# A change to a kernel

A Trainium2 kernel in raw Bass. Each change is traced through the code before it is run; then its result is given, and at the end why.

## The inputs

From the reference program:

~~~python
kernel_name = 'mk_adj_preln_d4_adj_r2_c3cbf2'
~~~

The reference program's inputs, by name, type and shape:

~~~text
x: float32 [64, 128, 256]
adj: float32 [128, 128]
L0_gnn_Wq: float32 [256, 256]
L0_gnn_Wk: float32 [256, 256]
L0_gnn_Wv: float32 [256, 256]
L1_gnn_W: float32 [256, 256]
L1_gnn_a: float32 [512, 1]
L1_gnn_beta: float32 [1]
L2_gnn_weight: float32 [256, 256]
L2_gnn_bias: float32 [256]
L3_gnn_Wq: float32 [256, 256]
L3_gnn_bq: float32 [256]
L3_gnn_Wk: float32 [256, 256]
L3_gnn_bk: float32 [256]
L3_gnn_Wv: float32 [256, 256]
L3_gnn_bv: float32 [256]
L3_gnn_Wo: float32 [256, 256]
L3_gnn_bo: float32 [256]
~~~

## The kernel

This version passes the check below. Parts that the changes do not touch are left out, as marked.

~~~python
from contextlib import ExitStack
import numpy as np
import concourse.bass as bass
from concourse import mybir
F32 = mybir.dt.float32
F32R = mybir.dt.float32r
ALU = mybir.AluOpType
ACT = mybir.ActivationFunctionType
AX_X = mybir.AxisListType.X
def gnn_stack_kernel(nc, x, adj, w):
    GRAPHS, N, D = x.shape
    PAIRS = GRAPHS // 2
    C = D // 128
    HEADS = 8
    HD = D // HEADS
    R = 128 // HD
# ... lines 17 to 20 left out
    assert N == 128 and C == 2 and HD == 32 and GRAPHS % 2 == 0
    with ExitStack() as ctx:
# ... lines 23 to 26 left out
        bank = [ctx.enter_context(nc.psum_tensor(f"bank{i}", [128, 512], F32)) for i in range(8)]
        xs = sb("xs", [128, GRAPHS, D])
        ident = sb("ident", [128, 128])
        ones = sb("ones", [128, 128])
        adj_sb = sb("adj_sb", [128, N])
# ... lines 32 to 34 left out
        wa2 = sb("wa2", [128, C, N])
        beta = sb("beta", [128, 1])
        nadjT = sb("nadjT", [128, N])
        w2 = [sb(f"w2_{k}", [128, C, D], F32R) for k in range(2)]
        rows = sb("rows", [128, 3, D])
        mbias = sb("mbias", [128, N])
        wq3 = [sb(f"wq3_{k}", [128, C, D], F32R) for k in range(2)]
        wk3 = [sb(f"wk3_{k}", [128, C, D], F32R) for k in range(2)]
# ... lines 43 to 55 left out
        hT = sb("hT", [128, C, 2, N])
        hTs = [sb(f"hTs{k}", [128, C, 2, N], F32R) for k in range(2)]
        yTs = [[sb(f"yTs{b}{k}", [128, C, 2, N], F32R) for k in range(2)] for b in range(2)]
        tT = sb("tT", [128, C, 2, N])
        val = sb("val", [128, 2, D + 1])
        val1 = sb("val1", [128, 2, D + 1])
        relm = sb("relm", [128, 2, N])
        relsq = sb("relsq", [128, 2, N])
        norm2 = sb("norm2", [128, 2])
        rnorm = sb("rnorm", [128, 2])
        wide = [sb(f"wide{g}", [128, HEADS, N]) for g in range(2)]
        prob = [sb(f"prob{g}", [128, HEADS, N]) for g in range(2)]
        probT = sb("probT", [128, HEADS, N])
        qT = sb("qT", [128, C, 2, N])
        kT = sb("kT", [128, C, 2, N])
        small = sb("small", [128, 64])
        oTs = [sb(f"oTs{k}", [128, 2, C, N], F32R) for k in range(2)]
        adj_pair = adj_sb[:, :].unsqueeze(1).to_broadcast([128, 2, N])
        mbias_pair = mbias[:, :].unsqueeze(1).to_broadcast([128, 2, N])
        def x_of(p, g):
            return xs[:, bass.ds(2 * p + g, 1), :].rearrange("p a d -> p (a d)")
        def x_pair(p):
            return xs[:, bass.ds(2 * p, 2), :]
        def since(n):
            return max(n, 0) if isinstance(n, int) else n
# ... lines 81 to 105 left out
        def transposes(pe_ps):
            for c in range(C):
                for g in range(2):
                    ins = nc.tensor.transpose(pe_ps[:, c * 2 * N + g * N:c * 2 * N + (g + 1) * N],
                                              xn[:, g, c * 128:(c + 1) * 128], ident[:, :])
# ... lines 111 to 116 left out
        t_done, tT_ready, v_done, v_ready = sem("l0_t_done"), sem("l0_tT_ready"), sem("l0_v_done"), sem("l0_v_ready")
# ... lines 118 to 121 left out
        out_done, x_done, dstep = sem("l0_out_done"), sem("l0_x_done"), sem("l0_dve_step")
# ... lines 123 to 131 left out
        with ExitStack() as cctx:
# ... lines 133 to 137 left out
            adjn = tmp("adjn", [128, N])
# ... lines 139 to 143 left out
            with nc.Block() as block:
# ... lines 145 to 157 left out
                def _(pool):
                    nc.gpsimd.memset(mhalf[:, :], -0.5).then_inc(c_mhalf, 1)
                    nc.gpsimd.memset(ident[:, :], 0.0).then_inc(c_zeros, 1)
                    nc.gpsimd.memset(ones[:, :], 1.0).then_inc(c_ones, 1)
                    pool.wait_ge(c_zeros, 1)
                    nc.gpsimd.affine_select(out=ident[:, :], in_=ident[:, :], compare_op=ALU.not_equal, fill=1.0,
# ... lines 164 to 171 left out
                def _(pe):
# ... lines 173 to 182 left out
                    for ps, src in ((WV, wv0), (W1, w1)):
                        for c in range(C):
                            for e in range(C):
                                ins = nc.tensor.transpose(ps[:, c * D + e * 128:c * D + (e + 1) * 128],
                                                          src[:, e, c * 128:(c + 1) * 128], ident[:, :])
                        ins.then_inc(turned, 1)
                    pe.wait_ge(adjn_ready, 1)
                    nc.tensor.transpose(AT[:, 0:N], adjn[:, :], ident[:, :]).then_inc(adjT_done, 1)
# ... lines 191 to 197 left out
                def _(dve):
# ... lines 199 to 234 left out
                    nc.vector.tensor_scalar(nadjT[:, :], AT[:, 0:N], deg[:, 3:4], None, ALU.mult)
                    for k, parts in enumerate((w2, wq3, wk3, wv3, wo3)):
# ... lines 237 to 248 left out
                def _(act):
# ... lines 250 to 258 left out
                    nc.scalar.copy(m_qk[0][:, :, :], as_chunks(MM)).then_inc(c_high, 1)
# ... lines 260 to 262 left out
                    nc.scalar.copy(wv0T[0][:, :, :], as_chunks(WV)).then_inc(c_high, 1)
                    act.wait_ge(low_ready, 1)
                    nc.scalar.activation(hT_flat, HT[:, :], ACT.Relu).then_inc(hT_ready, 1)
                    for k, parts in enumerate((w2, wq3, wk3, wv3, wo3)):
                        act.wait_ge(raw_loaded[k], 16)
                        nc.scalar.copy(parts[0][:, :, :], raw[k][:, :, :]).then_inc(c_high, 1)
# ... lines 269 to 280 left out
        def gather_nodes(pe, ps, p, src, xn_ready):
            pe.wait_ge(xn_ready, p + 1)
            for c in range(C):
                for g in range(2):
                    ins = nc.tensor.matmul(ps[:, (2 * c + g) * N:(2 * c + g + 1) * N],
# ... lines 286 to 292 left out
        def split_product(ps, lhsT, rhs):
            terms = [(a, b, c) for c in range(C) for a, b in PARTS]
            for n, (a, b, c) in enumerate(terms):
                ins = nc.tensor.matmul(ps, lhsT(a, c), rhs(b, c), start=(n == 0), stop=(n == len(terms) - 1))
            return ins
        def node_split_product(ps_g, weight, g):
            return split_product(ps_g, lambda k, c: hTs[k][:, c, g, :], lambda k, c: weight[k][:, c, :])
        def feature_product(ps, weight):
            for m in range(C):
                ins = split_product(ps[:, m * 2 * N:(m + 1) * 2 * N],
                                    lambda k, c: weight[k][:, c, m * 128:(m + 1) * 128],
                                    lambda k, c: hTs[k][:, c, :, :].rearrange("p g n -> p (g n)"))
            return ins
        HT, TT, VV, RR, NO, OO = bank[0:6]
        with nc.Block() as block:
            @block.sync
            def _(sp):
                sp.dma_start(xs[:, 2 * FIRST:2 * FIRST + 2, :],
                             x[2 * FIRST:2 * FIRST + 2, :, :].rearrange("g n d -> n g d")).then_inc(x_loaded, 16)
                with sp.Fori(FIRST + 1, PAIRS) as p:
                    sp.wait_ge(x_loaded, 16 * (p - FIRST))
                    sp.dma_start(x_pair(p), x[bass.ds(2 * p, 2), :, :].rearrange("g n d -> n g d")).then_inc(x_loaded, 16)
            @block.tensor
            def _(pe):
                def turn(p):
                    pe.wait_ge(xn_ready, p + 1)
                    pe.wait_ge(hT_ready, since(p))
                    transposes(HT).then_inc(tr_done, 1)
                def t_product(p):
                    pe.wait_ge(low_ready, p + 1)
                    feature_product(TT, m_qk).then_inc(t_done, 1)
                def values(p):
                    pe.wait_ge(v_ready, since(p))
                    for g in range(2):
                        ins = node_split_product(VV[:, g * D:(g + 1) * D], wv0T, g)
                    ins.then_inc(v_done, 1)
                def relation(p):
# ... lines 330 to 332 left out
                    for g in range(2):
                        for c in range(C):
                            ins = nc.tensor.matmul(RR[:, g * N:(g + 1) * N], hT[:, c, g, :], tT[:, c, g, :],
                                                   start=(c == 0), stop=(c == C - 1))
                    ins.then_inc(rel_done, 1)
                def outputs(p):
                    pe.wait_ge(relsq_ready, p + 1)
                    pe.wait_ge(x_done, since(p))
                    for g in range(2):
                        nc.tensor.matmul(NO[:, g:g + 1], relsq[:, g, :], ones[:, 0:1], start=True, stop=True)
                    pe.wait_ge(v_ready, p + 1)
# ... lines 344 to 347 left out
                turn(1)
                values(0)
                relation(0)
                def step(p):
                    t_product(p)
                    turn(p + 1)
                    values(p)
                    relation(p)
                    outputs(p - 1)
# ... lines 357 to 360 left out
                values(PAIRS - 1)
                relation(PAIRS - 1)
                outputs(PAIRS - 2)
                pe.wait_ge(l1_xn_ready, 1)
                transposes(HT).then_inc(l1_tr_done, 1)
                outputs(PAIRS - 1)
            @block.scalar
            def _(act):
# ... lines 369 to 376 left out
                def copy_t(p):
                    act.wait_ge(t_done, p + 1)
                    nc.scalar.copy(tT[:, :, :, :].rearrange("p c g n -> p (c g n)"), TT[:, :]).then_inc(tT_ready, 1)
                def copy_v(p):
                    act.wait_ge(v_done, p + 1)
                    act.wait_ge(out_done, since(p))
                    nc.scalar.copy(val[:, :, 0:D], VV[:, :].rearrange("p (g n) -> p g n", g=2)).then_inc(v_ready, 1)
# ... lines 384 to 398 left out
                nc.scalar.copy(hT_flat, HT[:, :]).then_inc(l1_hT_ready, 1)
# ... lines 400 to 420 left out
            def _(dve):
# ... lines 422 to 436 left out
                def mask(p):
                    dve.wait_ge(rel_done, p + 1)
                    dve.wait_ge(out_done, since(p))
                    nc.vector.tensor_tensor(relm[:, :, :], RR[:, 0:2 * N].rearrange("p (g n) -> p g n", g=2),
# ... lines 441 to 444 left out
                def update(p):
# ... lines 446 to 449 left out
                    ins.then_inc(x_done, 1)
# ... lines 451 to 474 left out
                dve.wait_ge(x_done, PAIRS)
# ... lines 476 to 478 left out
        prob_ready, pt_done, pt_ready, att_done = sem("l1_prob_ready"), sem("l1_pt_done"), sem("l1_pt_ready"), sem("l1_att_done")
        rinv_ready, bh_ready, u_ready, umin_ready = sem("l1_rinv_ready"), sem("l1_bh_ready"), sem("l1_u_ready"), sem("l1_umin_ready")
        eu_ready, elu_ready, x_done = sem("l1_eu_ready"), sem("l1_elu_ready"), sem("l1_x_done")
        leaky_ready = sem("l1_leaky_ready")
        stats_ready, rstd_ready, shift_ready = l1_stats_ready, l1_rstd_ready, l1_shift_ready
        HT, HG, PT, EE, UU = bank[0], (bank[1], bank[2]), bank[3], bank[4], bank[5]
# ... lines 485 to 488 left out
        eu = prob[0][:, 0:4, :].rearrange("p a n -> p (a n)")
        elu = prob[0][:, 4:8, :].rearrange("p a n -> p (a n)")
        e_sb, em, p1, p1T = (prob[1][:, 2 * k:2 * k + 2, :] for k in range(4))
        el = tT[:, 1, :, :]
        nmax, rsum, rinv = small[:, 0:2], small[:, 2:4], small[:, 4:6]
        with nc.Block() as block:
            @block.tensor
            def _(pe):
                def turn(p):
                    pe.wait_ge(xn_ready, p + 1)
                    transposes(HT).then_inc(tr_done, 1)
# ... lines 500 to 505 left out
                def turn_prob(p):
                    pe.wait_ge(prob_ready, p + 1)
                    pe.wait_ge(pt_ready, since(p))
                    for g in range(2):
                        ins = nc.tensor.transpose(PT[:, g * N:(g + 1) * N], p1[:, g, :], ident[:, :])
                    ins.then_inc(pt_done, 1)
                def spread(p):
                    pe.wait_ge(e_ready, since(p))
                    for c in range(C):
                        ins = nc.tensor.matmul(EE[:, 0:2 * N], wa2[:, c, :], hT[:, c, :, :].rearrange("p g n -> p (g n)"),
                                               start=(c == 0), stop=(c == C - 1))
                    ins.then_inc(e_done, 1)
                def attend(p, b):
                    pe.wait_ge(pt_ready, p + 1)
# ... lines 520 to 523 left out
                def step(p, b, first=False, last=False):
                    product(p)
                    if not first:
                        turn_prob(p - 1)
                    spread(p)
                    if not last:
                        turn(p + 1)
                    else:
                        gather_nodes(pe, HT, 0, xn, l2_xn_ready).then_inc(l2_yt_done, 1)
                    if not first:
                        attend(p - 1, 1 - b)
                step(0, 0, first=True)
# ... lines 536 to 540 left out
                step(PAIRS - 1, 1, last=True)
                turn_prob(PAIRS - 1)
                attend(PAIRS - 1, 1)
            @block.scalar
            def _(act):
# ... lines 546 to 548 left out
                def copy_hT(p):
                    act.wait_ge(tr_done, p + 1)
                    act.wait_ge(e_done, since(p))
                    nc.scalar.copy(hT_flat, HT[:, :]).then_inc(hT_ready, 1)
                def copy_h(p, b):
# ... lines 554 to 556 left out
                    for g in range(2):
                        ins = nc.scalar.copy(valb[b][:, g, :], HG[g][:, 0:D + 1])
                    ins.then_inc(val_ready, 1)
                def add_s1(p, b):
# ... lines 561 to 563 left out
                    for g in range(2):
                        ins = nc.scalar.activation(e_sb[:, g, :], EE[:, g * N:(g + 1) * N], ACT.Identity,
                                                   bias=valb[b][:, g, D:D + 1])
                    ins.then_inc(e_ready, 1)
                def softmax_exp(p):
                    act.wait_ge(nmax_ready, p + 1)
                    act.wait_ge(pt_done, since(p))
# ... lines 571 to 574 left out
                    ins.then_inc(prob_ready, 1)
                def copy_pT(p):
                    act.wait_ge(pt_done, p + 1)
                    act.wait_ge(att_done, since(p))
                    nc.scalar.copy(p1T, PT[:, 0:2 * N].rearrange("p (g n) -> p g n", g=2)).then_inc(pt_ready, 1)
# ... lines 580 to 583 left out
                def step(p, b, lag=2, last=False, norms=True):
                    copy_h(p, b)
                    if lag >= 1:
                        copy_pT(p - 1)
# ... lines 588 to 590 left out
                    if not last:
# ... lines 592 to 594 left out
                    elif not last:
# ... lines 596 to 608 left out
                step(PAIRS - 1, 1, last=True, norms=False)
                copy_pT(PAIRS - 1)
# ... lines 611 to 613 left out
            def _(pool):
# ... lines 615 to 618 left out
                def add(p):
                    pool.wait_ge(elu_ready, p + 1)
                    nc.gpsimd.tensor_tensor(x_pair(p), x_pair(p), elu.rearrange("p (g d) -> p g d", g=2),
                                            ALU.add).then_inc(x_done, 1)
# ... lines 623 to 640 left out
            def _(dve):
                def inverse_sum(p):
                    dve.wait_ge(prob_ready, p + 1)
                    nc.vector.reciprocal(rinv, rsum).then_inc(rinv_ready, 1)
                def elu_max(p):
                    dve.wait_ge(eu_ready, p + 1)
                    dve.wait_ge(x_done, since(p))
# ... lines 648 to 651 left out
                def mask(p):
                    dve.wait_ge(leaky_ready, p + 1)
                    dve.wait_ge(prob_ready, since(p))
# ... lines 655 to 670 left out
                def step(p, b, lag=2, norms=True, last=False):
# ... lines 672 to 676 left out
                    else:
                        ahead, step_sem, ready_sem = p + 3 - PAIRS, l2_step, l2_stats_ready
                        if last:
# ... lines 680 to 699 left out
                for p in range(PAIRS - 4, PAIRS):
                    step(p, p % 2, norms=p + 3 < PAIRS, last=p == PAIRS - 1)
# ... lines 702 to 708 left out
        bias_done, x_done = sem("l2_bias_done"), sem("l2_x_done")
        stats_ready, rstd_ready, shift_ready = l2_stats_ready, l2_rstd_ready, l2_shift_ready
        high_ready = sem("l2_high_ready")
        YT, OO, TQ = bank[0:2], bank[2:4], bank[7]
# ... lines 713 to 715 left out
        with nc.Block() as block:
            @block.tensor
            def _(pe):
# ... lines 719 to 721 left out
                def outputs(p, b):
                    pe.wait_ge(yt_ready, p + 1)
                    pe.wait_ge(x_done, since(p - 1))
                    for g in range(2):
                        ins = split_product(OO[b][:, g * D:(g + 1) * D], lambda k, c: yTs[b][k][:, c, g, :],
                                            lambda k, c: w2[k][:, c, :])
                    ins.then_inc(out_done, 1)
                for p in range(1, 4):
                    gather(p, p % 2)
                    outputs(p - 1, (p - 1) % 2)
                with pe.Fori(2, PAIRS // 2) as j:
                    for b in range(2):
                        gather(2 * j + b, b)
                        outputs(2 * j + b - 1, 1 - b)
                pe.wait_ge(l3_xn_ready, 1)
                transposes(TQ).then_inc(l3_tr_done, 1)
                outputs(PAIRS - 1, 1)
            @block.scalar
            def _(act):
# ... lines 741 to 743 left out
                def copy_high(p, b):
                    act.wait_ge(yt_done, p + 1)
                    act.wait_ge(out_done, since(p - 1))
                    nc.scalar.copy(yT_high[b], YT[b][:, :]).then_inc(high_ready, 1)
                for p in range(2):
                    copy_high(p, p)
                    normalise(p + 2, p)
                with act.Fori(1, PAIRS // 2 - 1) as j:
                    for b in range(2):
                        copy_high(2 * j + b, b)
                        normalise(2 * j + b + 2, b)
                copy_high(PAIRS - 2, 0)
                copy_high(PAIRS - 1, 1)
                act.wait_ge(l3_tr_done, 1)
                nc.scalar.activation(hT_high, TQ[:, :], ACT.Relu).then_inc(l3_high_ready, 1)
            @block.gpsimd
            def _(pool):
                def add_bias(p):
                    pool.wait_ge(xn_ready, p + 1)
                    nc.gpsimd.tensor_tensor(x_pair(p), x_pair(p), rows[:, 0:1, :].to_broadcast([128, 2, D]),
                                            ALU.add).then_inc(bias_done, 1)
                add_bias(0)
                root_and_shift(pool, 3, stats_ready, rstd_ready, shift_ready, 1)
                add_bias(1)
                with pool.Fori(2, PAIRS // 2) as j:
                    for b in range(2):
                        root_and_shift(pool, 2 * j + b, stats_ready, rstd_ready, shift_ready, b)
                        add_bias(2 * j + b - 2)
                inverse_root(pool, 0, l3_stats_ready, l3_rstd_ready)
                add_bias(PAIRS - 2)
                add_bias(PAIRS - 1)
                inverse_root(pool, 1, l3_stats_ready, l3_rstd_ready)
            @block.vector
            def _(dve):
                def low_part(p, b):
                    dve.wait_ge(high_ready, p + 1)
                    nc.vector.tensor_tensor(yT_low[b], YT[b][:, :], yT_high[b].bitcast(F32), ALU.subtract).then_inc(yt_ready, 1)
                def update(p, b):
                    dve.wait_ge(out_done, p + 1)
                    dve.wait_ge(bias_done, p + 1)
                    nc.vector.tensor_tensor(x_pair(p), OO[b][:, :].rearrange("p (g d) -> p g d", g=2), x_pair(p),
                                            ALU.add).then_inc(x_done, 1)
                def step(p, b, first=False, norms=True):
                    if norms:
                        dve.wait_ge(xn_ready, p + 2)
                        moments(dve, p + 3, dstep, 1 - b)
                    low_part(p, b)
                    if norms:
                        mean_variance(dve, p + 3, dstep, 1 - b)
                    if not first:
                        update(p - 2, b)
                    if norms:
                        root_argument(dve, p + 3, dstep, stats_ready, 1 - b)
                step(0, 0, first=True)
                step(1, 1, first=True)
                with dve.Fori(1, PAIRS // 2 - 2) as j:
                    for b in range(2):
                        step(2 * j + b, b)
                for p in range(PAIRS - 4, PAIRS):
                    step(p, p % 2, norms=p + 3 < PAIRS)
                    if p == PAIRS - 3:
                        dve.wait_ge(xn_ready, PAIRS - 1)
                        layer_norm_stats(dve, 0, l3_step, l3_stats_ready)
                    if p == PAIRS - 2:
                        dve.wait_ge(l3_rstd_ready, 1)
                        dve.wait_ge(yt_done, PAIRS - 1)
                        for g in range(2):
                            ins = nc.vector.tensor_scalar(xn[:, g, :], xs[:, g, :], mv[:, 0, g, 0:1], rstd[:, 0, g:g + 1],
                                                          ALU.subtract, ALU.mult)
                        ins.then_inc(l3_xn_ready, 1)
                dve.wait_ge(l3_high_ready, 1)
                nc.vector.scalar_tensor_tensor(hT_low, TQ[:, :], 0.0, hT_high.bitcast(F32), ALU.max,
                                               ALU.subtract).then_inc(l3_low_ready, 1)
                layer_norm_stats(dve, 1, l3_step, l3_stats_ready)
                update(PAIRS - 2, 0)
                update(PAIRS - 1, 1)
        xn_ready, tr_done, dstep = l3_xn_ready, l3_tr_done, l3_step
        q_done, q_ready, k_done, k_ready = sem("l3_q_done"), sem("l3_q_ready"), sem("l3_k_done"), sem("l3_k_ready")
        v_done, v_ready, s_done, s_masked = sem("l3_v_done"), sem("l3_v_ready"), sem("l3_s_done"), sem("l3_s_masked")
        high_ready, low_ready, o_high_ready = l3_high_ready, l3_low_ready, sem("l3_o_high_ready")
        nmax_ready, exp_done, rinv_ready = sem("l3_nmax_ready"), sem("l3_exp_done"), sem("l3_rinv_ready")
        prob_ready, pt_done, pt_ready = sem("l3_prob_ready"), sem("l3_pt_done"), sem("l3_pt_ready")
        o_done, o_ready, y_done, x_done = sem("l3_o_done"), sem("l3_o_ready"), sem("l3_y_done"), sem("l3_x_done")
# ... lines 827 to 833 stand in the diff
        with nc.Block() as block:
            @block.tensor
            def _(pe):
                def turn(p):
                    pe.wait_ge(xn_ready, p + 1)
                    pe.wait_ge(q_ready, since(p))
                    transposes(TQ).then_inc(tr_done, 1)
                def project_q(p):
# ... lines 842 to 849 stand in the diff
                def scores(t, g):
                    for r in range(R):
                        pe.wait_ge(s_masked, since(R * t + r + 1 - R))
                        for c in range(C):
                            rows_r = slice(HD * r, HD * (r + 1))
# ... lines 855 to 870 stand in the diff
                        pe.wait_ge(pt_ready, 2 * t + half + 1)
                        for r in range(2 * half, 2 * half + 2):
                            for c in range(C):
                                h = c * R + r
                                ins = nc.tensor.matmul(OT[HD * r:HD * (r + 1), c * N:(c + 1) * N],
                                                       val[:, g, HD * h:HD * (h + 1)], probT[:, r * C + c, :], start=True, stop=True)
                    ins.then_inc(o_done, 1)
# ... lines 878 to 884 stand in the diff
                    pe.wait_ge(q_ready, p + 1)
# ... lines 886 to 892 stand in the diff
                        attend(2 * p - 1, 1)
# ... lines 894 to 905 stand in the diff
                        project_v(2 * p + 2, 0)
                project_q(0)
                project_k(0)
                project_v(0, 0)
                pair(0, first=True)
                pair(1)
# ... lines 912 to 918 stand in the diff
            def _(act):
                def relu_high(p):
                    act.wait_ge(tr_done, p + 1)
                    act.wait_ge(v_done, since(2 * p))
                    nc.scalar.activation(hT_high, TQ[:, :], ACT.Relu).then_inc(high_ready, 1)
                def copy_q(p):
                    act.wait_ge(q_done, p + 1)
                    for c in range(C):
                        ins = nc.scalar.activation(qT[:, c, :, :].rearrange("p g n -> p (g n)"), TQ[:, c * 2 * N:(c + 1) * 2 * N],
                                                   ACT.Identity, bias=bq[:, c:c + 1], scale=QSCALE)
                    ins.then_inc(q_ready, 1)
                def exponentials(t, g, half, start=0, end=4):
                    act.wait_ge(nmax_ready, 2 * t + half + 1)
                    for k in range(4 * half + start, 4 * half + end):
                        ins = nc.scalar.activation(prob[g][:, k, :], wide[g][:, k, :], ACT.Exp, bias=nmax[g][:, k:k + 1],
# ... lines 934 to 951 stand in the diff
                    exponentials(2 * p, 0, 0, start=1)
# ... lines 953 to 962 stand in the diff
                pair(0, first=True)
# ... lines 964 to 970 stand in the diff
                def add_bias(p):
                    pool.wait_ge(xn_ready, p + 1)
                    nc.gpsimd.tensor_tensor(x_pair(p), x_pair(p), rows[:, 2:3, :].to_broadcast([128, 2, D]),
                                            ALU.add).then_inc(bias_done, 1)
                def divide(t, g, half):
                    pool.wait_ge(rinv_ready, 2 * t + half + 1)
                    heads = slice(4 * half, 4 * half + 4)
                    nc.gpsimd.tensor_tensor(prob[g][:, heads, :], prob[g][:, heads, :],
                                            rinv[g][:, heads].unsqueeze(2).to_broadcast([128, 4, N]),
                                            ALU.mult).then_inc(prob_ready, 1)
                def pair(p, norms=True):
                    add_bias(p)
                    divide(2 * p, 0, 0)
                    divide(2 * p, 0, 1)
                    divide(2 * p + 1, 1, 0)
                    if norms:
                        inverse_root(pool, p + 3, stats_ready, rstd_ready)
                    divide(2 * p + 1, 1, 1)
                inverse_root(pool, 2, stats_ready, rstd_ready)
                with pool.Fori(0, PAIRS - 3) as p:
                    pair(p)
                for p in range(PAIRS - 3, PAIRS):
                    pair(p, norms=False)
            @block.vector
            def _(dve):
                def normalise(p):
                    dve.wait_ge(rstd_ready, p + 1)
                    dve.wait_ge(tr_done, since(p))
                    for g in range(2):
                        ins = nc.vector.tensor_scalar(xn[:, g, :], x_of(p, g), mv[:, 0, g, 0:1], rstd[:, 0, g:g + 1],
                                                      ALU.subtract, ALU.mult)
                    ins.then_inc(xn_ready, 1)
# ... lines 1003 to 1009 stand in the diff
                    dve.wait_ge(v_done, t + 1)
                    nc.vector.tensor_tensor(val[:, g, 0:D], VV[:, 0:D], rows[:, 1, :], ALU.add).then_inc(v_ready, 1)
                def mask_max(t, g, half):
                    for r in range(2 * half, 2 * half + 2):
                        dve.wait_ge(s_done, R * t + r + 1)
                        nc.vector.tensor_tensor(wide[g][:, r * C:(r + 1) * C, :],
                                                SS[r][:, 0:C * N].rearrange("p (c n) -> p c n", c=C),
                                                mbias_pair, ALU.add).then_inc(s_masked, 1)
                    dve.wait_ge(s_masked, R * t + 2 * half + 2)
                    nc.vector.tensor_reduce(nmax[g][:, 4 * half:4 * half + 4], wide[g][:, 4 * half:4 * half + 4, :],
                                            AX_X, ALU.max, negate=True).then_inc(nmax_ready, 1)
                def inverse(t, g, half):
                    dve.wait_ge(exp_done, 2 * t + half + 1)
                    nc.vector.reciprocal(rinv[g][:, 4 * half:4 * half + 4],
                                         rsum[g][:, 4 * half:4 * half + 4]).then_inc(rinv_ready, 1)
                def low_h(p):
                    dve.wait_ge(high_ready, p + 1)
                    nc.vector.scalar_tensor_tensor(hT_low, TQ[:, :], 0.0, hT_high.bitcast(F32), ALU.max,
                                                   ALU.subtract).then_inc(low_ready, 1)
                def low_o(t, g):
                    dve.wait_ge(o_high_ready, t + 1)
                    nc.vector.tensor_tensor(oTs[1][:, g, :, :], OT[:, 0:D].rearrange("p (c n) -> p c n", c=C),
                                            oTs[0][:, g, :, :].bitcast(F32), ALU.subtract).then_inc(o_ready, 1)
# ... lines 1033 to 1039 stand in the diff
                    mask_max(2 * p, 0, 1)
                    if not first:
# ... lines 1042 to 1057 stand in the diff
                        copy_k(p + 1)
                    if norms:
                        mean_variance(dve, p + 3, dstep)
                        root_argument(dve, p + 3, dstep, stats_ready)
                    if not last:
                        copy_v(2 * p + 2, 0)
                    inverse(2 * p + 1, 1, 1)
                    low_o(2 * p, 0)
                normalise(1)
                copy_k(0)
                copy_v(0, 0)
                layer_norm_stats(dve, 2, dstep, stats_ready)
                pair(0, first=True)
                with dve.Fori(1, PAIRS - 3) as p:
                    pair(p)
                pair(PAIRS - 3, norms=False)
                pair(PAIRS - 2, norms=False, normal=False)
                pair(PAIRS - 1, last=True, norms=False, normal=False)
                low_o(2 * PAIRS - 1, 1)
                update(PAIRS - 1)
            @block.sync
            def _(sp):
                with sp.Fori(0, PAIRS) as p:
                    sp.wait_ge(x_done, 1)
                    sp.wait_ge(x_done, p + 1)
                    sp.dma_start(out[bass.ds(2 * p, 2), :, :].rearrange("g n d -> n g d"), x_pair(p)).then_inc(stored, 16)
                sp.wait_ge(stored, 16 * PAIRS)
_INS = ["x", "adj", "L0_gnn_Wq", "L0_gnn_Wk", "L0_gnn_Wv", "L1_gnn_W", "L1_gnn_a", "L1_gnn_beta", "L2_gnn_weight",
        "L2_gnn_bias", "L3_gnn_Wq", "L3_gnn_bq", "L3_gnn_Wk", "L3_gnn_bk", "L3_gnn_Wv", "L3_gnn_bv", "L3_gnn_Wo", "L3_gnn_bo"]
def kernel(**inputs):
    import numpy as _np
    import concourse.bacc as _bacc
    from concourse import mybir as _mybir
    from concourse.bass_utils import run_bass_kernel_spmd as _run
    nc = _bacc.Bacc("TRN2", target_bir_lowering=False, num_devices=1)
    arrays, aps = {}, {}
    for name in _INS:
        a = _np.ascontiguousarray(inputs[name])
        arrays[f"in_{name}_dram"] = a
        aps[name] = nc.dram_tensor(f"in_{name}_dram", a.shape, _mybir.dt.from_np(a.dtype), kind="ExternalInput").ap()
    aps["out"] = nc.dram_tensor("out_0_dram", inputs["x"].shape, _mybir.dt.from_np(_np.dtype("float32")),
                                kind="ExternalOutput").ap()
    gnn_stack_kernel(nc, aps["x"], aps["adj"], aps)
    r = _run(nc, [arrays], core_ids=[0])
    return r.results[0]["out_0_dram"]
~~~

## The check

Each version is built for the chip and then run in the instruction-level simulator with its race detector on. The run must end, and the outputs must be finite and agree with the reference within bounds. A version can fail by a data race, a semaphore race, a deadlock, NaN or inf, wrong values, a read of memory that it has not written, or a refusal by the build. The simulator fills memory that was never written with NaN and refuses most reads of bytes that still belong to an earlier tile.

## Change 1, to the kernel above

~~~diff
--- before.py
+++ after.py
@@ -827,7 +827,8 @@
         stats_ready, rstd_ready = l3_stats_ready, l3_rstd_ready
         bias_done, stored = sem("l3_bias_done"), sem("l3_stored")
         SS, PT, OT, TQ = bank[0:4], bank[4:6], bank[6], bank[7]
-        VV, KY = PT
+        VV, YY = PT
+        KK = SS[3]
         nmax = [small[:, 8 * g:8 * g + 8] for g in range(2)]
         rsum = [small[:, 24 + 8 * g:32 + 8 * g] for g in range(2)]
         rinv = [small[:, 40 + 8 * g:48 + 8 * g] for g in range(2)]
@@ -842,8 +843,8 @@
                     pe.wait_ge(low_ready, p + 1)
                     feature_product(TQ, wq3).then_inc(q_done, 1)
                 def project_k(p):
-                    pe.wait_ge(pt_ready, since(4 * p - 2))
-                    feature_product(KY, wk3).then_inc(k_done, 1)
+                    pe.wait_ge(s_masked, 2 * R * p)
+                    feature_product(KK, wk3).then_inc(k_done, 1)
                 def project_v(t, g):
                     pe.wait_ge(pt_ready, since(2 * t - 3))
                     node_split_product(VV[:, 0:D], wv3, g).then_inc(v_done, 1)
@@ -855,16 +856,15 @@
                             ins = nc.tensor.matmul(SS[r][:, c * N:(c + 1) * N], qT[rows_r, c, g, :], kT[rows_r, c, g, :],
                                                    start=True, stop=True)
                         ins.then_inc(s_done, 1)
-                def turn_prob(t, g, values, outputs):
-                    for half in range(2):
-                        pe.wait_ge(prob_ready, 2 * t + half + 1)
-                        if half == 0:
-                            pe.wait_ge(v_ready, values)
-                        else:
-                            pe.wait_ge(x_done, outputs)
-                        for k in range(4):
-                            ins = nc.tensor.transpose(PT[half][:, k * N:(k + 1) * N], prob[g][:, 4 * half + k, :], ident[:, :])
-                        ins.then_inc(pt_done, 1)
+                def turn_prob(t, g, half, values=None, outputs=None):
+                    pe.wait_ge(prob_ready, 2 * t + half + 1)
+                    if half == 0:
+                        pe.wait_ge(v_ready, values)
+                    if outputs is not None:
+                        pe.wait_ge(x_done, outputs)
+                    for k in range(4):
+                        ins = nc.tensor.transpose(PT[half][:, k * N:(k + 1) * N], prob[g][:, 4 * half + k, :], ident[:, :])
+                    ins.then_inc(pt_done, 1)
                 def attend(t, g):
                     pe.wait_ge(o_ready, since(t))
                     for half in range(2):
@@ -878,7 +878,7 @@
                 def project_o(p):
                     pe.wait_ge(o_ready, 2 * p + 2)
                     for g in range(2):
-                        ins = split_product(KY[:, g * D:(g + 1) * D], lambda k, c: oTs[k][:, g, c, :],
+                        ins = split_product(YY[:, g * D:(g + 1) * D], lambda k, c: oTs[k][:, g, c, :],
                                             lambda k, c: wo3[k][:, c, :])
                     ins.then_inc(y_done, 1)
                 def pair(p, first=False, last=False):
@@ -886,20 +886,20 @@
                     pe.wait_ge(k_ready, p + 1)
                     scores(2 * p, 0)
                     if not first:
-                        turn_prob(2 * p - 1, 1, 2 * p + 1, since(p - 1))
-                    if not last:
-                        turn(p + 1)
-                    if not first:
+                        turn_prob(2 * p - 1, 1, 0, values=2 * p + 1)
+                        turn_prob(2 * p - 1, 1, 1)
                         attend(2 * p - 1, 1)
                     if first:
                         pe.wait_ge(v_ready, 1)
                     project_v(2 * p + 1, 1)
+                    scores(2 * p + 1, 1)
                     if not first:
                         project_o(p - 1)
-                    scores(2 * p + 1, 1)
-                    turn_prob(2 * p, 0, 2 * p + 2, since(p))
+                    turn_prob(2 * p, 0, 0, values=2 * p + 2)
                     if not last:
                         project_q(p + 1)
+                    turn_prob(2 * p, 0, 1, outputs=since(p))
+                    if not last:
                         project_k(p + 1)
                     attend(2 * p, 0)
                     if not last:
@@ -912,7 +912,8 @@
                 with pe.Fori(2, PAIRS - 1) as p:
                     pair(p)
                 pair(PAIRS - 1, last=True)
-                turn_prob(2 * PAIRS - 1, 1, 2 * PAIRS, PAIRS - 1)
+                turn_prob(2 * PAIRS - 1, 1, 0, values=2 * PAIRS)
+                turn_prob(2 * PAIRS - 1, 1, 1)
                 attend(2 * PAIRS - 1, 1)
                 project_o(PAIRS - 1)
             @block.scalar
@@ -934,18 +935,18 @@
                                                    accum_out=rsum[g][:, k:k + 1])
                     if end == 4:
                         ins.then_inc(exp_done, 1)
-                def copy_pT(t):
-                    for half in range(2):
-                        act.wait_ge(pt_done, 2 * t + half + 1)
-                        act.wait_ge(o_done, since(t))
-                        nc.scalar.copy(probT[:, 4 * half:4 * half + 4, :].rearrange("p r n -> p (r n)"),
-                                       PT[half][:, :]).then_inc(pt_ready, 1)
+                def copy_pT(t, half):
+                    act.wait_ge(pt_done, 2 * t + half + 1)
+                    act.wait_ge(o_done, since(t))
+                    nc.scalar.copy(probT[:, 4 * half:4 * half + 4, :].rearrange("p r n -> p (r n)"),
+                                   PT[half][:, :]).then_inc(pt_ready, 1)
                 def copy_o(t, g):
                     act.wait_ge(o_done, t + 1)
                     nc.scalar.copy(oTs[0][:, g, :, :].rearrange("p c n -> p (c n)"), OT[:, 0:D]).then_inc(o_high_ready, 1)
                 def pair(p, first=False, last=False):
                     if not first:
-                        copy_pT(2 * p - 1)
+                        copy_pT(2 * p - 1, 0)
+                        copy_pT(2 * p - 1, 1)
                     exponentials(2 * p, 0, 0, end=1)
                     if not first:
                         copy_o(2 * p - 1, 1)
@@ -953,10 +954,12 @@
                     if not last:
                         relu_high(p + 1)
                     exponentials(2 * p, 0, 1)
-                    copy_pT(2 * p)
-                    exponentials(2 * p + 1, 1, 0)
+                    exponentials(2 * p + 1, 1, 0, end=2)
+                    copy_pT(2 * p, 0)
+                    exponentials(2 * p + 1, 1, 0, start=2)
                     if not last:
                         copy_q(p + 1)
+                    copy_pT(2 * p, 1)
                     exponentials(2 * p + 1, 1, 1)
                     copy_o(2 * p, 0)
                 copy_q(0)
@@ -964,7 +967,8 @@
                 with act.Fori(1, PAIRS - 1) as p:
                     pair(p)
                 pair(PAIRS - 1, last=True)
-                copy_pT(2 * PAIRS - 1)
+                copy_pT(2 * PAIRS - 1, 0)
+                copy_pT(2 * PAIRS - 1, 1)
                 copy_o(2 * PAIRS - 1, 1)
             @block.gpsimd
             def _(pool):
@@ -1003,7 +1007,7 @@
                 def copy_k(p):
                     dve.wait_ge(k_done, p + 1)
                     for c in range(C):
-                        ins = nc.vector.tensor_scalar(kT[:, c, :, :].rearrange("p g n -> p (g n)"), KY[:, c * 2 * N:(c + 1) * 2 * N],
+                        ins = nc.vector.tensor_scalar(kT[:, c, :, :].rearrange("p g n -> p (g n)"), KK[:, c * 2 * N:(c + 1) * 2 * N],
                                                       bk[:, c:c + 1], None, ALU.add)
                     ins.then_inc(k_ready, 1)
                 def copy_v(t, g):
@@ -1033,7 +1037,7 @@
                 def update(p):
                     dve.wait_ge(y_done, p + 1)
                     dve.wait_ge(bias_done, p + 1)
-                    nc.vector.tensor_tensor(x_pair(p), KY[:, :].rearrange("p (g d) -> p g d", g=2), x_pair(p),
+                    nc.vector.tensor_tensor(x_pair(p), YY[:, :].rearrange("p (g d) -> p g d", g=2), x_pair(p),
                                             ALU.add).then_inc(x_done, 1)
                 def pair(p, first=False, last=False, norms=True, normal=True):
                     mask_max(2 * p, 0, 0)
@@ -1042,16 +1046,16 @@
                         low_o(2 * p - 1, 1)
                     copy_v(2 * p + 1, 1)
                     inverse(2 * p, 0, 0)
+                    mask_max(2 * p + 1, 1, 0)
                     if not last:
                         low_h(p + 1)
+                    inverse(2 * p, 0, 1)
                     if not first:
                         update(p - 1)
-                    inverse(2 * p, 0, 1)
-                    mask_max(2 * p + 1, 1, 0)
                     mask_max(2 * p + 1, 1, 1)
+                    inverse(2 * p + 1, 1, 0)
                     if normal:
                         normalise(p + 2)
-                    inverse(2 * p + 1, 1, 0)
                     if norms:
                         moments(dve, p + 3, dstep)
                     if not last:
~~~

### Trace

1. Hunks in order.
- Names: `VV, YY = PT` puts V in bank 4 and Y in bank 5. `KK = SS[3]` puts K in bank 3 in place of `KY` (bank 5).
- `project_k`: waits `s_masked >= 2*R*p` instead of a `pt_ready` count, and writes bank 3.
- PE `turn_prob`: one half per call, with `v_ready` for half 0 and `x_done` only if given.
- `project_o`: `KY` becomes `YY`, same bank 5.
- PE `pair`: `turn_prob` calls are split, `scores(2p+1,1)` moves before `project_o`, `project_q` goes between the two halves, and the lines `if not last: turn(p + 1)` are removed.
- PE tail: two half calls.
- ACT `copy_pT`: one half per call, placed apart among the exponentials, and the tail likewise.
- DVE `copy_k` reads `KK`, `update` reads `YY`, and `pair` reorders `mask_max`, `inverse`, `low_h`, `update` and `normalise`.

2. Bank 3 at the first trip. `project_k(0)` waits `s_masked >= 0`, which passes at once. Could it meet an older user of bank 3? Layer 2 uses `OO = bank[2:4]`, read last by `update(PAIRS - 1, 1)` in the previous `nc.Block()`. Inside layer 3, nothing earlier touches bank 3. Then `scores(0,0)` writes SS[3] only after `pe.wait_ge(k_ready, p + 1)` = 1, which `copy_k(0)` gives after reading bank 3. That pair of accesses is ordered.

3. Bank 3 at later trips. For p = 1, `2 * R * p` = 8 with R = 4. `scores(0,0)` and `scores(1,1)` produce exactly 8 masks, each incrementing `s_masked` after its read. The eighth is SS[3] of t = 1. So bank 3 is drained before K of pair 1 is written. kT is rewritten by `copy_k(1)` after `k_done` 2, and PE finishes matmuls in program order, so `scores(1,1)` has read kT by then. This placement is sound, provided the DVE gets to `mask_max(1,1,1)` before PE needs it.

4. Does that DVE order hold? DVE pair(0) is `mask_max(0,0,0)`, `mask_max(0,0,1)`, `copy_v(1,1)`, `inverse(0,0,0)`, `mask_max(1,1,0)`, `low_h(1)`, `inverse(0,0,1)`, `mask_max(1,1,1)`, and so on. The `low_h(1)` step waits `high_ready >= 2`, so who supplies that count has to be found.

5. Counts on `high_ready`. In layer 3 it is `l3_high_ready`. Layer 2's ACT increments it once: `nc.scalar.activation(hT_high, TQ[:, :], ACT.Relu).then_inc(l3_high_ready, 1)`. The second comes from ACT `relu_high(1)`, which begins `act.wait_ge(tr_done, p + 1)`, i.e. `tr_done >= 2`.

6. Counts on `tr_done`, which is `l3_tr_done`. Layer 2's PE gives one: `transposes(TQ).then_inc(l3_tr_done, 1)`. In layer 3 the only other printed increment is inside `def turn(p)`: `transposes(TQ).then_inc(tr_done, 1)`. Is `turn` still called? Before the change, `pair` called `turn(p + 1)` between `turn_prob(2p-1)` and `attend(2p-1)`. The changed hunk covers `pair` from its `k_ready` wait through the final `if not last:`, and its 20 new lines are: `k_ready` wait, `scores`, `if not first`, two `turn_prob`, `attend`, `if first` with its wait, `project_v`, `scores`, `if not first`, `project_o`, `turn_prob`, `if not last`, `project_q`, `turn_prob`, `if not last`, `project_k`, `attend`, `if not last`. The body of that last `if` is the printed `project_v(2 * p + 2, 0)`. The line above the hunk is the `q_ready` wait.

7. Could a call stand outside `pair`? After `pair` comes `project_q(0)`, `project_k(0)`, `project_v(0, 0)`, `pair(0, first=True)`, `pair(1)`, the `Fori` with `pair(p)`, the last pair and the tail. None is `turn`. The helpers `project_k`, `scores`, `turn_prob`, `attend` and `project_o` are shown in full between the listing and the diff, and none calls it. So `tr_done` stays at 1 for the whole of layer 3.

8. Walk to the stop, pair 0.
- ACT: `copy_q(0)`, `exponentials(0,0,0,end=1)`, `exponentials(0,0,0,start=1)`, then `relu_high(1)` waits `tr_done >= 2` for ever. No `copy_pT(0,0)` and no `copy_q(1)` follow.
- PE: `scores(0,0)`; `v_ready >= 1` met; `project_v(1,1)`; `scores(1,1)` waits `s_masked` 1 to 4, which the DVE supplies; `turn_prob(0,0,0)` waits `prob_ready >= 1` and `v_ready >= 2`, both reachable. Then `project_q(1)` waits `low_ready >= 2`.
- DVE: stops at `low_h(1)` on `high_ready >= 2`.
`low_ready` needs `low_h(1)`, which needs `relu_high(1)`, which needs the transpose that no instruction performs. Pool stops at `divide(0,0,1)`, since `inverse(0,0,1)` stands behind `low_h(1)`. The output store waits `x_done >= 1`, which never comes.

9. Does anything race before that point? `project_v(1,1)` overwrites bank 4 after `v_ready >= 1`, so V of t = 0 has been read. `turn_prob(0,0,0)` writes bank 4 after `v_ready >= 2`. `mask_max(1,1,0)` reads banks 0 and 1 after `s_done` 5 and 6; PE meanwhile writes banks 2 and 3, whose t = 0 masks are awaited by `s_masked` 3 and 4. It writes `wide[1]`, which in layer 3 no exponential has read yet. These close.

10. Later places, briefly. With `x_done` dropped from the `turn_prob(2p-1,1,1)` call, the last `YY` that bank 5 held is that of pair p-2, whose update was awaited by `outputs=since(p-1)` in the preceding pair. `project_o(p-1)` then overwrites bank 5 after `o_ready >= 2p`, which follows both `copy_pT` halves through `attend`. That is sound too, though never reached.

11. Operands stay legal: bank 3 takes 512 fp32 columns, one bank, with PE writing and DVE reading.

12. Weighing: the lost `turn(p + 1)` stops PE, ACT and DVE in the first pair on every schedule, with no race found ahead of it. The forecast is a hang in layer 3.

Verdict before the run: it deadlocks (chance of passing: 2 in 100).

### Result

The version deadlocked.

~~~text
DeadlockException: Deadlock detected!
simulate(): machine quiescent with 36 timeline(s) still parked — deadlock:
  core 0 I-2245: parked on SemWait { wait: SyncWait { sync_type: semaphore, id: 164, ant_name: Some("l3_low_ready"), wait_mode: sem_ge_imm, wait_value: Some(2), wait_reg: None }, receive_overhead_ns: 29 }
  core 0 I-2743: parked on SemWait { wait: SyncWait { sync_type: semaphore, id: 162, ant_name: Some("l3_tr_done"), wait_mode: sem_ge_imm, wait_value: Some(2), wait_reg: None }, receive_overhead_ns: 4 }
  core 0 I-2929: parked on SemWait { wait: SyncWait { sync_type: semaphore, id: 199, ant_name: Some("l3_rinv_ready"), wait_mode: sem_ge_reg, wait_value: None, wait_reg: Some("Pool_tmp_2926") }, receive_overhead_ns: 35 }
  core 0 I-3021: parked on SemWait { wait: SyncWait { sync_type: semaphore, id: 163, ant_name: Some("l3_high_ready"), wait_mode: sem_ge_imm, wait_value: Some(2), wait_reg: None }, receive_overhead_ns: 7 }
  core 0 I-3023: parked on 
~~~

## Trying a fix

Steps 6 to 8 found it: `l3_tr_done`, `l3_high_ready` and `l3_low_ready` are each parked short of 2 because `pair` lost `turn(p + 1)`. `l3_rinv_ready` waits behind them; its count is in a register, and the message is cut after I-3023.

~~~diff
--- before.py
+++ after.py
@@ -886,4 +886,6 @@
                     pe.wait_ge(k_ready, p + 1)
                     scores(2 * p, 0)
+                    if not last:
+                        turn(p + 1)
                     if not first:
                         turn_prob(2 * p - 1, 1, 0, values=2 * p + 1)
~~~

`turn(p + 1)` again raises `tr_done` to p + 2. Its `q_ready` count is already awaited by `pair`, and `normalise(p + 1)` precedes `copy_k(p)`, so `xn_ready` needs nothing later. Bank 7 is rewritten only after `copy_q(p)`, and `project_q(p + 1)` follows `low_h(p + 1)`. The risk is a hidden fault in the split halves or the move of K to bank 3; their printed counts close for every pair. Chance of passing: 91 in 100.

The patched version passed the check.

The pass confirms that the lost call was the fault, and no second fault showed behind it; it proves none of the change's hunks alone, and the patched version was not run on a chip. The patch cures the fault and adds no wait beyond those of `turn`. It keeps every part of the change except the removal of the call. The call now stands ahead of the two `turn_prob` halves; before `attend(2 * p - 1, 1)`, its earlier neighbour, is another place for it.

## Why change 1 failed

The rule is plain counting in the code: a wait for at least 2 cannot pass when the increments total 1. Before the change, `turn(p + 1)` in every pair but the last supplied both the increment and the transposed data behind it. A chip would hang as well: the Trainium skill's page "Debugging Trainium Hangs" lists unsatisfiable semaphore waits as a cause.

The trace in hindsight. The trace's forecast was right. Step 6 decided it, by listing the 20 new lines of `pair` and finding no `turn`; step 7 excluded another caller, and step 8 walked to the stop. The pass of the patched version agrees with steps 3 and 10, which found K's move to bank 3 and the reuse of bank 5 ordered; the failing run never reached those later trips.

To carry over. When a rewrite of an issue order regroups calls under `if not first:` and `if not last:`, check that every helper of the old list is still called, and recount each semaphore whose increment lives inside a helper that was dropped.
